# A change to a kernel

A Trainium2 kernel in Tile. Each change is traced through the code before it is run; then its result is given, and at the end why.

## The inputs

The reference program's inputs, by name, type and shape:

~~~text
L0_attn_u: float32 [4, 2048, 512]
L0_attn_W_omega: float32 [64, 512]
L0_attn_b_omega: float32 [64]
L0_attn_W_zeta: float32 [64, 512]
L0_attn_b_zeta: float32 [64]
L0_attn_W_B: float32 [128, 512]
L0_attn_b_B: float32 [128]
L0_attn_C: float32 [512, 128]
L0_attn_D_mat: float32 [512, 512]
L0_ffn_W_r: float32 [512, 512]
L0_ffn_W_k: float32 [512, 512]
L0_ffn_W_v: float32 [512, 512]
L0_ffn_mu_r: float32 [512]
L0_ffn_mu_k: float32 [512]
L0_c: float32 [4, 512]
L0_wmod: float32 [512, 3072]
~~~

## The kernel

This version passes the check below.

~~~python
from contextlib import ExitStack
import concourse.bass as bass
import concourse.tile as tile
from concourse import mybir
from concourse.bass import ts
from concourse.masks import make_identity
from concourse._compat import with_exitstack
F32 = mybir.dt.float32
AF = mybir.ActivationFunctionType
ALU = mybir.AluOpType
PSUM = bass.MemoryType.PSUM
DRAM = bass.MemoryType.DRAM
DT = 0.01
OMEGA_MIN = 0.0001
OMEGA_MAX = 100.0
GATE_MIN = 0.25
EPS = 1e-5
P = 128
B, T, D, M = 4, 2048, 512, 64
KC = D // P
W = 256
NT = W // P
Q = B // 2
L = 8
NB = T // W
NCH = W // L
QC = Q * NCH
SA, CM, CA, SB, CB = range(5)
class Unit:
    def __init__(self, i):
        self.s, self.b = divmod(i, B)
        self.t0 = self.s * W
        self.tag = f"{self.s}_{self.b}"
@with_exitstack
def adaln_layer_kernel(ctx: ExitStack, tc: tile.TileContext, x, x_t, c_t, wmod, w_gate, w_b, b_gate, b_f, c_mat, d_mat,
                       d_t, w_r, w_k, w_v, mu_r, mu_k, out):
    nc = tc.nc
    const = ctx.enter_context(tc.tile_pool(name="const", bufs=1))
    dram = ctx.enter_context(tc.tile_pool(name="dram", bufs=1, space=DRAM))
    ident = const.tile([P, P], F32, name="ident")
    make_identity(nc, ident)
    ctx.enter_context(tc.manual_schedule())
    ones = const.tile([P, P], F32, name="ones")
    neg_half = const.tile([P, NT], F32, name="neg_half")
    start = const.tile([P, 2, Q], F32, name="start")
    mod = const.tile([P, 5, KC, B], F32, name="mod")
    gb = const.tile([P, KC, B], F32, name="gb")
    d0 = const.tile([P, B, D], F32, name="d0")
    cg = const.tile([P, B, D], F32, name="cg")
    dg = const.tile([P, B, KC, D], F32, name="dg")
    wgb = const.tile([P, B, KC, 4 * M], F32, name="wgb")
    wvb = const.tile([P, B, KC, D], F32, name="wvb")
    bias = const.tile([P, 2, B], F32, name="bias")
    rs = const.tile([P, B, T // P], F32, name="rs")
    now_f = const.tile([P, B, 2, KC], F32, name="now_f")
    prev_f = const.tile([P, B, 2, KC], F32, name="prev_f")
    first_f = const.tile([P, B, 2, KC], F32, name="first_f")
    carry = const.tile([P, B, KC], F32, name="carry")
    wr = const.tile([P, KC, D], F32, name="wr")
    wk = const.tile([P, KC, D], F32, name="wk")
    bcol = const.tile([P, 2], F32, name="bcol")
    mus = const.tile([P, 2, KC], F32, name="mus")
    omus = const.tile([P, 2, KC], F32, name="omus")
    musm = const.tile([P, 2, KC], F32, name="musm")
    ga = const.tile([P, KC, B], F32, name="ga")
    off = const.tile([P, KC, B], F32, name="off")
    d0c = const.tile([P, KC, B], F32, name="d0c")
    spare = const.tile([P, 1], F32, name="spare")
    ct = const.tile([P, KC, B], F32, name="ct")
    sig = const.tile([P, KC, B], F32, name="sig")
    st = const.tile([P, KC, B], F32, name="st")
    p1 = ctx.enter_context(tc.tile_pool(name="p1", bufs=1))
    p2 = ctx.enter_context(tc.tile_pool(name="p2", bufs=2))
    p3 = ctx.enter_context(tc.tile_pool(name="p3", bufs=3))
    ps1 = ctx.enter_context(tc.tile_pool(name="ps1", bufs=1, space=PSUM))
    ps2 = ctx.enter_context(tc.tile_pool(name="ps2", bufs=2, space=PSUM))
    ps3 = ctx.enter_context(tc.tile_pool(name="ps3", bufs=3, space=PSUM))
    def room_transposed(u):
        return p3.tile([P, KC, W], F32, tag="xt", name=f"xt_{u.tag}")
    def load_transposed(u, t, queue=nc.sync):
        for n in range(NT):
            queue.dma_start(t[:, :, ts(n, P)], x_t[u.b, u.t0 // P + n])
    def load_natural(u, t, queue=nc.sync):
        queue.dma_start(t, x[u.b, u.t0 : u.t0 + W, :].rearrange("(n p) d -> p n d", p=P))
    def tile_stats(src, mv, name):
        stats = p2.tile([P, 6], F32, tag="stats", name=f"stats_{name}")
        nc.vector.bn_stats(stats, src)
        nc.vector.bn_aggr(mv, stats)
    y_of = {}
    class Part:
        def __init__(self, s, q0, nq, pre, f):
            self.s, self.q0, self.nq, self.qc = s, q0, nq, nq * NCH
            self.pre, self.f = (
                t.rearrange("p (j l q c) -> p j l q c", j=2, l=L, q=nq) for t in (pre, f)
            )
            self.tag = f"{s}_{q0}"
    parts_of = {}
    def part(s, q):
        if s not in parts_of:
            pre, f = (
                p2.tile([P, 2 * L * QC], F32, tag=tag, name=f"{tag}_{s}") for tag in ("pre", "f")
            )
            if s == 0:
                n = 2 * L * NCH
                parts_of[s] = [Part(s, h, 1, pre[:, ts(h, n)], f[:, ts(h, n)]) for h in range(Q)]
            else:
                parts_of[s] = [Part(s, 0, Q, pre, f)] * Q
        return parts_of[s][q]
    class Gates:
        def __init__(self, unit):
            self.u = unit
            self.r = rs[:, unit.b, unit.t0 // P : unit.t0 // P + NT]
        def load(self):
            self.xs = []
            for n in range(NT):
                t = p3.tile([P, D], F32, tag="xs", name=f"xs_{self.u.tag}_{n}")
                nc.sync.dma_start(t, x[self.u.b, self.u.t0 + n * P : self.u.t0 + (n + 1) * P, :])
                self.xs.append(t)
        def norm_dve(self):
            tag = self.u.tag
            mv = p2.tile([P, NT, 2], F32, tag="mv", name=f"mv_a{tag}")
            for n in range(NT):
                tile_stats(self.xs[n], mv[:, n, :], f"a{tag}_{n}")
            var = p2.tile([P, NT], F32, tag="var", name=f"var_{tag}")
            nc.vector.tensor_scalar_add(var, mv[:, :, 1], EPS)
            nc.gpsimd.tensor_tensor(self.r, var, neg_half, ALU.pow)
        def norm(self, junk=False):
            tag = self.u.tag
            mean = p2.tile([P, NT], F32, tag="nmean", name=f"nmean_{tag}")
            var = p2.tile([P, NT], F32, tag="var", name=f"var_{tag}")
            to = self.xs
            if junk:
                t = p1.tile([P, 2, W], F32, tag="g", name=f"junk_{tag}")
                to = [t.rearrange("p i w -> p (i w)")] * NT
            for n, (t, src) in enumerate(zip(to, self.xs)):
                nc.scalar.activation(t, src, AF.Identity, scale=-1.0 / D, accum_out=mean[:, n : n + 1])
            for n, (t, src) in enumerate(zip(to, self.xs)):
                nc.scalar.activation(
                    t, src if junk else t, AF.Square, scale=1.0 if junk else -float(D), bias=mean[:, n : n + 1],
                    accum_out=var[:, n : n + 1],
                )
            nc.gpsimd.tensor_scalar(var, var, 1.0 / D, EPS, ALU.mult, ALU.add)
            nc.gpsimd.tensor_tensor(self.r, var, neg_half, ALU.pow)
        def send(self, queue=nc.sync):
            self.row = dram.tile([W], F32, tag=f"st{self.u.tag}", name=f"st_{self.u.tag}")
            queue.dma_start(self.row.rearrange("(n p) -> p n", p=P), self.r)
        def load_t(self):
            self.xt = room_transposed(self.u)
            load_transposed(self.u, self.xt)
        def spread(self, queue=nc.sync):
            self.bc = p2.tile([P, W], F32, tag="bc", name=f"bc_{self.u.tag}")
            queue.dma_start(self.bc, self.row.unsqueeze(0).broadcast_to([P, W]))
        def diagonal(self, room):
            self.diag = room
            for n in range(NT):
                nc.vector.tensor_scalar_mul(self.diag[:, ts(n, P)], ident, self.r[:, n : n + 1])
        def spread_now(self):
            self.bc = p2.tile([P, W], F32, tag="bc", name=f"bc_{self.u.tag}")
            pb = ps3.tile([P, W], F32, tag="px", name=f"pb_{self.u.tag}")
            for n in range(NT):
                nc.tensor.matmul(pb[:, ts(n, P)], ones, self.diag[:, ts(n, P)], start=True, stop=True)
            nc.scalar.copy(self.bc, pb)
        def project(self):
            u = self.u
            b = u.b
            self.pg = ps1.tile([P, 2, W], F32, tag="pg", name=f"pg_{u.tag}")
            for i in range(2):
                for k in range(KC):
                    nc.tensor.matmul(
                        self.pg[:, i, :], wgb[:, b, k, ts(i, P)], self.xt[:, k, :], start=(k == 0), stop=(k == KC - 1)
                    )
        def multiply(self):
            self.g = p1.tile([P, 2, W], F32, tag="g", name=f"g_{self.u.tag}")
            nc.vector.tensor_mul(self.g, self.pg, self.bc.unsqueeze(1).broadcast_to([P, 2, W]))
        def deliver(self, share=False):
            u, g = self.u, self.g
            s, b = u.s, u.b
            q, hs = b // 2, slice((b % 2) * M, (b % 2) * M + M)
            to = part(s, q)
            for i, dst in enumerate((to.pre, to.f)):
                for j in range(2):
                    src = slice(j * M, j * M + M)
                    there = dst[hs, j, :, q - to.q0, :].rearrange("p l c -> p c l")
                    here = g[src, i, :].rearrange("p (c l) -> p c l", l=L)
                    if share and i == 1:
                        nc.vector.tensor_scalar_add(there, here, bias[src, i, b : b + 1])
                    else:
                        nc.scalar.activation(there, here, AF.Identity, bias=bias[src, i, b : b + 1])
    def scan(s, q=0):
        to = part(s, q)
        pre, f, nq, qc = to.pre, to.f, to.nq, to.qc
        n_soft = nq * W
        env = {}
        def place(pool, tag, name, n, width):
            return pool.tile([P, width], F32, tag=tag, name=f"{name}_{to.tag}")[:, :n]
        def soften_act():
            o, z = (pre[:, j].rearrange("p l q c -> p (l q c)") for j in range(2))
            t = env["t"] = place(p1, "soft", "soft", n_soft, Q * W)
            nc.scalar.activation(t, o, AF.Abs)
            nc.scalar.activation(t, t, AF.Exp, scale=-1.0)
            nc.scalar.activation(z, z, AF.Exp)
            nc.scalar.activation(t, t, AF.Ln, bias=1.0)
        def soften(lo, hi):
            t = env["t"][:, lo:hi]
            o, z = (pre[:, j].rearrange("p l q c -> p (l q c)")[:, lo:hi] for j in range(2))
            nc.vector.scalar_tensor_tensor(o, o, 0.0, t, ALU.max, ALU.add)
            nc.vector.tensor_scalar(o, o, OMEGA_MIN, OMEGA_MAX, ALU.max, ALU.min)
            nc.vector.scalar_tensor_tensor(o, o, DT, o, ALU.mult, ALU.mult)
            nc.vector.tensor_scalar(t, o, DT, 1.0, ALU.mult, ALU.add)
            nc.vector.scalar_tensor_tensor(z, z, 1.0, t, ALU.add, ALU.mult)
            nc.vector.reciprocal(z, z)
        def at(kind, l):
            return pre[:, kind, l].rearrange("p q c -> p (q c)")
        def both(l):
            return f[:, :, l].rearrange("p i q c -> p i (q c)")
        cols = []
        def chunk_step(l):
            new = place(p2, "new", f"new{l}", 6 * qc, 6 * QC).rearrange("p (i j n) -> p i j n", i=2, j=3)
            gl, al = at(0, l), at(1, l)
            if l == 0:
                nc.scalar.copy(new[:, 0, 0], al)
                nc.scalar.copy(new[:, 1, 1], al)
                nc.scalar.copy(new[:, :, 2], both(0))
                nc.vector.tensor_scalar_mul(new[:, 1, 0], al, DT)
                nc.vector.scalar_tensor_tensor(new[:, 0, 1], al, -1.0, gl, ALU.mult, ALU.mult)
                cols.append(new)
                return
            prev = cols[-1]
            uv = place(p1, "uv", f"uv{l}", 6 * qc, 6 * QC).rearrange("p (i j n) -> p i j n", i=2, j=3)
            gv = place(p1, "gv", f"gv{l}", 3 * qc, 3 * QC).rearrange("p (j n) -> p j n", j=3)
            nc.vector.tensor_mul(
                uv.rearrange("p i j n -> p (i j) n"),
                prev.rearrange("p i j n -> p (i j) n"),
                al.unsqueeze(1).broadcast_to([P, 6, qc]),
            )
            nc.vector.tensor_mul(gv, uv[:, 1], gl.unsqueeze(1).broadcast_to([P, 3, qc]))
            nc.vector.scalar_tensor_tensor(new[:, 1], uv[:, 0], DT, uv[:, 1], ALU.mult, ALU.add)
            nc.vector.tensor_sub(new[:, 0], uv[:, 0], gv)
            nc.vector.tensor_add(new[:, :, 2, :], new[:, :, 2, :], both(l))
            cols.append(new)
        levels = []
        def join(v):
            if v == 0:
                levels.append(cols[-1])
            low = levels[-1].rearrange("p i j (n two) -> p i j n two", two=2)
            n = qc >> (v + 1)
            early, late = low[:, :, :, :, 0], low[:, :, :, :, 1]
            up, tmp = (
                place(p1, tag, f"{tag}_{v}", 6 * n, width).rearrange("p (i j n) -> p i j n", i=2, j=3)
                for tag, width in ((f"up{v}", 6 * (QC >> (v + 1))), ("uptmp", 3 * QC))
            )
            for i, dst in enumerate((up, tmp)):
                nc.vector.tensor_mul(
                    dst,
                    early[:, i].unsqueeze(1).broadcast_to([P, 2, 3, n]),
                    late[:, :, i, :].unsqueeze(2).broadcast_to([P, 2, 3, n]),
                )
            nc.vector.tensor_add(
                up.rearrange("p i j n -> p (i j) n"),
                up.rearrange("p i j n -> p (i j) n"),
                tmp.rearrange("p i j n -> p (i j) n"),
            )
            nc.vector.tensor_add(up[:, :, 2, :], up[:, :, 2, :], late[:, :, 2, :])
            levels.append(up)
        def apply(dst, m, state, n):
            pr = place(p1, "pr", f"pr{len(levels)}", 4 * n, 2 * QC).rearrange("p (i j n) -> p i j n", i=2, j=2)
            nc.vector.tensor_mul(pr, m[:, :, 0:2], state.unsqueeze(1).broadcast_to([P, 2, 2, n]))
            nc.vector.tensor_add(pr[:, :, 0, :], pr[:, :, 0, :], pr[:, :, 1, :])
            nc.vector.tensor_add(dst, pr[:, :, 0, :], m[:, :, 2])
        def fall_start():
            sts = env["sts"] = place(p1, "sts", "sts", 2 * qc, 2 * QC).rearrange("p (i n) -> p i n", i=2)
            sc = sts.rearrange("p i (q c) -> p i q c", q=nq)
            state = start[:, :, to.q0 : to.q0 + nq]
            nc.vector.tensor_copy(sc[:, :, :, 0], state)
            apply(state, levels.pop(), sc[:, :, :, 0], nq)
        def fall():
            m = levels.pop().rearrange("p i j (n two) -> p i j n two", two=2)[:, :, :, :, 0]
            n = qc >> (len(levels) + 1)
            step = qc // n
            by = env["sts"].rearrange("p i (n r) -> p i n r", r=step)
            apply(by[:, :, :, step // 2], m, by[:, :, :, 0], n)
        def state_step(l):
            prev = env["sts"] if l == 0 else both(l - 1)
            now = both(l)
            uv, uf = (
                place(p1, tag, f"{tag}_{l}", 2 * qc, 2 * QC).rearrange("p (i n) -> p i n", i=2) for tag in ("uv2", "uf2")
            )
            gv = place(p1, "gv2", f"gv2_{l}", qc, QC)
            nc.vector.tensor_mul(uv, prev, at(1, l).unsqueeze(1).broadcast_to([P, 2, qc]))
            nc.vector.tensor_mul(gv, uv[:, 1], at(0, l))
            nc.vector.tensor_add(uf, uv, now)
            nc.vector.tensor_sub(now[:, 0], uf[:, 0], gv)
            nc.vector.scalar_tensor_tensor(now[:, 1], uv[:, 0], DT, uf[:, 1], ALU.mult, ALU.add)
        def by_batch():
            if s not in y_of:
                y_of[s] = p2.tile([P, B, W], F32, tag="y", name=f"y_{s}")
            for q in range(nq):
                for i in range(2):
                    t = pre[:, i].rearrange("p l q c -> p (l q c)")[:, ts(q, W)]
                    nc.scalar.copy(t.rearrange("p (c l) -> p l c", l=L), f[:, i, :, q, :])
                    for r in range(2):
                        nc.sync.dma_start(y_of[s][ts(i, M), 2 * (to.q0 + q) + r, :], t[ts(r, M), :])
        depth = NCH.bit_length() - 1
        part_cost = 1.0 if nq == Q else 0.58
        steps = (
            [(lambda h=h: soften(h * W, (h + 1) * W), 3.5) for h in range(nq)]
            + [(lambda l=l: chunk_step(l), (1.8 if l else 0.7) * part_cost) for l in range(L)]
            + [(lambda v=v: join(v), 1.0 * part_cost) for v in range(depth)]
            + [(fall_start, 0.8 * part_cost)]
            + [(fall, 0.6 * part_cost) for v in range(depth)]
            + [(lambda l=l: state_step(l), 1.25 * part_cost) for l in range(L)]
        )
        return [(soften_act, 0), None] + steps + [None, (by_batch, 0)]
    class Finish:
        def __init__(self, unit):
            self.u, self.tag = unit, f"c{unit.tag}"
        def room(self):
            self.x = p3.tile([P, NT, D], F32, tag="x", name=f"x_{self.u.tag}")
        def load(self):
            u = self.u
            if not hasattr(self, "x"):
                self.room()
                load_natural(u, self.x)
            if not hasattr(self, "h"):
                self.h = room_transposed(u)
                load_transposed(u, self.h)
        def shift(self):
            xt = self.x
            nc.gpsimd.tensor_tensor(xt, xt, d0[:, self.u.b, :].unsqueeze(1).broadcast_to([P, NT, D]), ALU.add)
        def direct(self, n):
            u = self.u
            pd = ps3.tile([P, D], F32, tag="px", name=f"pd_{self.tag}_{n}")
            for k in range(KC):
                nc.tensor.matmul(pd, self.h[:, k, ts(n, P)], dg[:, u.b, k, :], start=(k == 0), stop=(k == KC - 1))
            return pd
        def add_direct(self, n, pd):
            u, xt = self.u, self.x[:, n, :]
            r = rs[:, u.b, u.t0 // P + n : u.t0 // P + n + 1]
            nc.vector.scalar_tensor_tensor(xt, pd, r, xt, ALU.mult, ALU.add)
        def products(self):
            self.pd = [self.direct(n) for n in range(NT)]
        def add_products(self):
            for n in range(NT):
                self.add_direct(n, self.pd[n])
        pd = None
        row = None
        def states(self, n):
            u = self.u
            pc = ps3.tile([P, D], F32, tag="px", name=f"pc_{self.tag}_{n}")
            if self.row is not None:
                pick = ident[:B, u.b : u.b + 1].broadcast_to([B, P])
                nc.tensor.matmul(pc, pick, self.row, start=True, stop=False)
            nc.tensor.matmul(pc, y_of[u.s][:, u.b, ts(n, P)], cg[:, u.b, :], start=(self.row is None), stop=True)
            return pc
        def attend(self, between):
            xt = self.x
            mv = p2.tile([P, NT, 2], F32, tag="mv", name=f"mv_{self.tag}")
            for n in range(NT):
                pd = self.direct(n) if self.pd is None else None
                pc = self.states(n)
                if pd is not None:
                    self.add_direct(n, pd)
                nc.vector.tensor_add(xt[:, n, :], xt[:, n, :], pc)
                tile_stats(xt[:, n, :], mv[:, n, :], f"{self.tag}_{n}")
                if n == 0:
                    between()
            rstd = p2.tile([P, NT], F32, tag="rstd", name=f"rstd_{self.tag}")
            nmr = p2.tile([P, NT], F32, tag="nmr", name=f"nmr_{self.tag}")
            nc.vector.tensor_scalar_add(rstd, mv[:, :, 1], EPS)
            nc.vector.tensor_scalar_mul(nmr, mv[:, :, 0], -1.0)
            nc.gpsimd.tensor_tensor(rstd, rstd, neg_half, ALU.pow)
            nc.gpsimd.tensor_tensor(nmr, nmr, rstd, ALU.mult)
            self.xn = p1.tile([P, NT, D], F32, tag="xn", name=f"xn_{self.tag}")
            for n in range(NT):
                nc.scalar.activation(
                    self.xn[:, n, :], xt[:, n, :], AF.Identity, bias=nmr[:, n : n + 1], scale=rstd[:, n : n + 1]
                )
        def mix(self, between):
            xn, b = self.xn, self.u.b
            mixed = self.mixed = p1.tile([P, 2, KC, W], F32, tag="mixed", name=f"mixed_{self.tag}")
            edge = p2.tile([P, 2, KC], F32, tag="edge", name=f"edge_{self.tag}")
            if self.u.s == 0:
                nc.gpsimd.tensor_copy(edge, first_f[:, b])
            else:
                nc.gpsimd.tensor_tensor(
                    edge, prev_f[:, b], carry[:, b, :].unsqueeze(1).broadcast_to([P, 2, KC]), ALU.mult
                )
            pts = []
            for g in range(KC // 2):
                pt = ps2.tile([P, 2, W], F32, tag="pt", name=f"pt_{self.tag}_{g}")
                for j in range(2):
                    for n in range(NT):
                        nc.tensor.transpose(pt[:, j, ts(n, P)], xn[:, n, ts(2 * g + j, P)], ident)
                pts.append(pt)
            for i in (1, 0):
                for k in (0, 2, 1, 3):
                    pt, m = pts[k // 2][:, k % 2, :], mixed[:, i, k, :]
                    nc.scalar.activation(
                        m, pt, AF.Identity, bias=mod[:, SB, k, b : b + 1], scale=now_f[:, b, i, k : k + 1]
                    )
                    nc.vector.scalar_tensor_tensor(
                        m[:, 1:], pt[:, : W - 1], prev_f[:, b, i, k : k + 1], m[:, 1:], ALU.mult, ALU.add
                    )
                nc.gpsimd.tensor_tensor(mixed[:, i, :, 0], mixed[:, i, :, 0], edge[:, i, :], ALU.add)
                if i == 1:
                    between()
            for g, pt in enumerate(pts):
                nc.vector.tensor_copy(carry[:, b, 2 * g : 2 * g + 2], pt[:, :, W - 1])
        def key(self):
            mixed = self.mixed
            act = self.act = p1.tile([P, KC, W], F32, tag="act", name=f"act_{self.tag}")
            for e in range(KC // 2):
                pk = ps2.tile([P, 2, W], F32, tag="pm", name=f"pk_{self.tag}_{e}")
                for j in range(2):
                    for k in range(KC):
                        nc.tensor.matmul(
                            pk[:, j, :], wk[:, k, ts(2 * e + j, P)], mixed[:, 1, k, :],
                            start=(k == 0), stop=(k == KC - 1),
                        )
                a = act[:, 2 * e : 2 * e + 2, :]
                nc.scalar.activation(a, pk, AF.Relu)
                nc.scalar.activation(a, a, AF.Square)
        def receptance(self):
            mixed = self.mixed
            self.r = []
            for n in range(NT):
                pr = ps2.tile([P, D], F32, tag="pm", name=f"pr_{self.tag}_{n}")
                for k in range(KC):
                    nc.tensor.matmul(pr, mixed[:, 0, k, ts(n, P)], wr[:, k, :], start=(k == 0), stop=(k == KC - 1))
                r = p2.tile([P, D], F32, tag="r", name=f"r_{self.tag}_{n}")
                nc.scalar.activation(r, pr, AF.Sigmoid)
                self.r.append(r)
        def value(self, between):
            act, xt, u = self.act, self.x, self.u
            for n in range(NT):
                pv = ps2.tile([P, D], F32, tag="pm", name=f"pv_{self.tag}_{n}")
                for k in range(KC):
                    nc.tensor.matmul(pv, act[:, k, ts(n, P)], wvb[:, u.b, k, :], start=(k == 0), stop=(k == KC - 1))
                r = self.r[n]
                nc.vector.tensor_mul(r, pv, r)
                nc.vector.tensor_add(r, r, xt[:, n, :])
                nc.sync.dma_start(out[u.b, u.t0 + n * P : u.t0 + (n + 1) * P, :], r)
                if n == 0:
                    between()
    fin = [Finish(Unit(i)) for i in range(NB * B)]
    gts = [Gates(Unit(i)) for i in range(NB * B)]
    def wmod_to(dst, j, pieces=1):
        n = KC // pieces
        for h in range(pieces):
            nc.sync.dma_start(
                dst[:, h * n : (h + 1) * n, :],
                wmod[h * n * P : (h + 1) * n * P, ts(j, D)].rearrange("(k p) n -> p k n", p=P),
            )
        return dst
    def weights_to(dst, src, queue):
        queue.dma_start(dst, src.rearrange("(k p) n -> p k n", p=P))
    side = []
    def take(budget):
        if side and side[0] is None:
            side.pop(0)
        while side and side[0] is not None and budget > 0:
            f, cost = side.pop(0)
            f()
            budget -= cost
    for f in fin[:3]:
        f.room()
    for i in (0, 2, 1):
        gts[i].xt = room_transposed(gts[i].u)
    fin[0].h, fin[1].h = gts[0].xt, gts[1].xt
    for i in range(3):
        gts[i].xs = [fin[i].x[:, n, :] for n in range(NT)]
    def load_both(i):
        load_natural(gts[i].u, fin[i].x)
        load_transposed(gts[i].u, gts[i].xt)
    wraw = p1.tile([P, KC, 2, 2 * M], F32, tag="xn", name="wraw")
    mixed_room = p1.tile([P, 2, KC, W], F32, tag="mixed", name="dt_room")
    dt = mixed_room.rearrange("p i k w -> p (i k w)").rearrange("p (k n) -> p k n", k=KC)
    dn, wn = wr, wvb[:, 3]
    room = p2.tile([P, B, W], F32, tag="y", name="room").rearrange("p b w -> p (b w)")
    cn = room[:, :D].rearrange("p (k n) -> p k n", k=KC)
    d0row = room[:B, D:]
    nc.sync.dma_start(ct, c_t.rearrange("(k p) b -> p k b", p=P))
    wm_ca = wmod_to(wvb[:, 0], 1, pieces=4)
    for i, src in enumerate((w_gate, w_b)):
        weights_to(wraw[:, :, i, :], src, nc.scalar)
    nc.scalar.dma_start(bcol[:, 0], b_gate.rearrange("j m -> (j m)"))
    nc.scalar.dma_start(bcol[:, 1], b_f.rearrange("j m -> (j m)"))
    for i, mu in enumerate((mu_r, mu_k)):
        nc.scalar.dma_start(mus[:, i, :], mu.rearrange("(k p) -> p k", p=P))
    nc.vector.memset(ones, 1.0)
    nc.vector.memset(neg_half, -0.5)
    nc.vector.memset(start, 0.0)
    nc.scalar.activation(sig, ct, AF.Sigmoid)
    nc.vector.tensor_mul(st, ct, sig)
    load_both(0)
    wm_sa = wmod_to(wvb[:, 1], 0)
    load_both(1)
    wm_ga = wmod_to(wvb[:, 2], 2)
    def mod_cols(wm, name):
        pt = ps2.tile([P, KC, B], F32, tag="pt", name=name)
        for e in range(KC):
            for k in range(KC):
                nc.tensor.matmul(pt[:, e, :], wm[:, k, ts(e, P)], st[:, k, :], start=(k == 0), stop=(k == KC - 1))
        return pt
    def gate_cols(dst, pt, name):
        sgn = const.tile([P, KC, B], F32, name=f"sgn{name}")
        nc.vector.tensor_scalar(sgn, pt, 0.0, 2.0, ALU.is_ge, ALU.mult)
        nc.vector.tensor_scalar_sub(sgn, sgn, 1.0)
        nc.vector.tensor_mul(dst, pt, sgn)
        nc.vector.tensor_scalar_max(dst, dst, GATE_MIN)
        nc.vector.tensor_mul(dst, dst, sgn)
    def shared_products(b):
        pw = ps2.tile([P, 4 * M], F32, tag="pm", name=f"pw{b}")
        for k in range(KC):
            nc.tensor.matmul(
                pw, mod[:, CM, k, b : b + 1].broadcast_to([P, P]), wraw[:, k].rearrange("p i n -> p (i n)"),
                start=(k == 0), stop=(k == KC - 1),
            )
        return pw
    def shared_weights(b, pw):
        for k in range(KC):
            nc.vector.scalar_tensor_tensor(
                wgb[:, b, k, :], wraw[:, k].rearrange("p i n -> p (i n)"), mod[:, CA, k, b : b + 1], pw,
                ALU.mult, ALU.subtract,
            )
    def pick(dst, row, b):
        nc.tensor.matmul(dst, ident[:B, b : b + 1].broadcast_to([B, P]), row, start=True, stop=True)
    def d_scaled(b):
        pc = ps3.tile([P, D], F32, tag="px", name=f"pca{b}")
        pick(pc, carow[:B, :], b)
        nc.vector.tensor_mul(dg[:, b], dn, pc.unsqueeze(1).broadcast_to([P, KC, D]))
    class Turn:
        def __init__(self, dst, src, scale, b, shift=None, name=""):
            self.dst, self.src, self.scale, self.b, self.shift, self.name = dst, src, scale, b, shift, name
        def rows(self):
            for e in range(KC):
                a, b = self.dst[:, e, :], self.b
                if self.shift is None:
                    nc.scalar.mul(a, self.src[:, e, :], self.scale[:, e, b : b + 1])
                else:
                    nc.scalar.activation(
                        a, self.src[:, e, :], AF.Identity, scale=self.scale[:, e, b : b + 1],
                        bias=self.shift[:, e, b : b + 1],
                    )
        def turn(self):
            self.pts = [
                ps2.tile([P, D], F32, tag="pt" if k < 2 else "pm", name=f"turn_{self.name}{self.b}_{k}")
                for k in range(KC)
            ]
            for k, pt in enumerate(self.pts):
                for e in range(KC):
                    nc.tensor.transpose(pt[:, ts(e, P)], self.dst[:, e, ts(k, P)], ident)
        def keep(self):
            for k, pt in enumerate(self.pts):
                nc.scalar.copy(self.dst[:, k, :], pt)
    class TurnC:
        def __init__(self, b):
            self.b = b
            self.nat = cg[:, b, :].rearrange("p (k n) -> p k n", k=KC)
        def rows(self):
            for e in range(KC):
                nc.scalar.mul(self.nat[:, e, :], cn[:, e, :], ga[:, e, self.b : self.b + 1])
        def turn(self):
            self.pt = ps2.tile([P, D], F32, tag="pt", name=f"turn_c{self.b}")
            for e in range(KC):
                nc.tensor.transpose(self.pt[:, ts(e, P)], self.nat[:, e, :], ident)
        def keep(self):
            nc.scalar.copy(cg[:, self.b, :], self.pt)
    def shift_factors():
        nc.gpsimd.tensor_scalar(omus, mus, -1.0, 1.0, ALU.mult, ALU.add)
        nc.gpsimd.tensor_scalar(musm, mus, 1.0, 0.0, ALU.subtract, ALU.add)
        for b in range(B):
            scale = mod[:, CB, :, b].unsqueeze(1).broadcast_to([P, 2, KC])
            shift = mod[:, SB, :, b].unsqueeze(1).broadcast_to([P, 2, KC])
            nc.gpsimd.tensor_tensor(now_f[:, b], mus, scale, ALU.mult)
            nc.gpsimd.tensor_tensor(prev_f[:, b], omus, scale, ALU.mult)
            nc.gpsimd.tensor_tensor(first_f[:, b], musm, shift, ALU.mult)
    def shift_rows():
        for b in range(B):
            pr = ps3.tile([P, D], F32, tag="px", name=f"pd0_{b}")
            pick(pr, d0row, b)
            nc.scalar.copy(d0[:, b, :], pr)
    pr = ps2.tile([P, D], F32, tag="pm", name="pca_rows")
    for k in range(KC):
        nc.tensor.matmul(pr[:B, :], st[:, k, :], wm_ca[:, k, :], start=(k == 0), stop=(k == KC - 1))
    carow = p2.tile([P, D], F32, tag="r", name="carow")
    nc.scalar.activation(carow[:B, :], pr[:B, :], AF.Identity, bias=1.0)
    nc.scalar.activation(spare, neg_half[:, :1], AF.Exp)
    weights_to(dn, d_mat, nc.scalar)
    weights_to(dt, d_t, nc.scalar)
    weights_to(cn, c_mat, nc.scalar)
    weights_to(wn, w_v, nc.scalar)
    pt = ps2.tile([P, KC, B], F32, tag="pt", name="pca_cols")
    for k in range(KC):
        nc.tensor.transpose(pt[:, k, :], carow[:B, ts(k, P)], ident[:B, :B])
    nc.vector.tensor_copy(mod[:, CA], pt)
    nc.vector.tensor_scalar_mul(mod[:, CM], mod[:, CA], 1.0 / D)
    gts[0].norm_dve()
    for b in range(2):
        shared_weights(b, shared_products(b))
    gts[0].diagonal(cg[:, 0, :W])
    gts[0].spread_now()
    nc.vector.tensor_copy(mod[:, SA], mod_cols(wm_sa, "psa"))
    load_natural(gts[2].u, fin[2].x)
    load_transposed(gts[2].u, gts[2].xt)
    gts[3].load()
    gts[3].xt = p1.tile([P, KC, W], F32, tag="act", name="xt_3")
    load_transposed(gts[3].u, gts[3].xt)
    wm_cb = wmod_to(wvb[:, 0], 4)
    pb = ps2.tile([P, 2, B], F32, tag="pt", name="pbias")
    for i in range(2):
        for k in range(KC):
            nc.tensor.matmul(pb[:, i, :], wraw[:, k, i, :], mod[:, SA, k, :], start=(k == 0), stop=(k == KC - 1))
    gts[1].norm_dve()
    nc.vector.tensor_add(bias, pb, bcol.unsqueeze(2).broadcast_to([P, 2, B]))
    gts[1].diagonal(cg[:, 1, :W])
    gts[0].project()
    gts[0].multiply()
    gts[0].deliver(share=True)
    gts[1].spread_now()
    gts[1].project()
    wm_sb = wmod_to(wvb[:, 1], 3)
    weights_to(wk, w_k, nc.sync)
    gts[1].multiply()
    gts[1].deliver(share=True)
    side += scan(0, 0)
    take(0.1)
    d_scaled(0)
    d_scaled(1)
    take(3.4)
    pmean = ps3.tile([P, KC, 2, B], F32, tag="px", name="pmean")
    for e in range(KC):
        for k in range(KC):
            nc.tensor.matmul(
                pmean[:, e], dt[:, k, ts(e, P)], mod[:, SA : CM + 1, k, :], start=(k == 0), stop=(k == KC - 1)
            )
    pt = mod_cols(wm_ga, "pga")
    wm_gb = wmod_to(wvb[:, 2], 5)
    for i in (2, 3):
        gts[i].norm(junk=(i == 2))
        gts[i].send(nc.gpsimd)
    gate_cols(ga, pt, "a")
    nc.vector.tensor_mul(d0c, pmean[:, :, 0, :], ga)
    nc.vector.scalar_tensor_tensor(off, pmean[:, :, 1, :], -1.0, ga, ALU.mult, ALU.mult)
    turn_d = [Turn(dg[:, b], dg[:, b], ga, b, off, "d") for b in range(B)]
    turn_c = [TurnC(b) for b in range(B)]
    turn_v = [Turn(wvb[:, b], wn, gb, b, None, "v") for b in range(B)]
    pt = mod_cols(wm_cb, "pcb")
    turn_d[0].rows()
    turn_c[0].rows()
    take(1.6)
    nc.vector.tensor_scalar_add(mod[:, CB], pt, 1.0)
    turn_d[0].turn()
    turn_d[0].keep()
    pt = mod_cols(wm_sb, "psb")
    turn_c[0].turn()
    turn_c[0].keep()
    xt45 = wvb[:, 1].rearrange("p k d -> p (k d)").rearrange("p (i k w) -> p i k w", i=2, k=KC)
    gts[4].load()
    for i in (4, 5):
        gts[i].xt = xt45[:, i - 4]
        load_transposed(gts[i].u, gts[i].xt)
    take(4.5)
    nc.vector.tensor_copy(mod[:, SB], pt)
    shift_factors()
    gts[2].spread(nc.gpsimd)
    gts[3].spread(nc.gpsimd)
    pws = [shared_products(b) for b in (2, 3)]
    pr = ps2.tile([P, D], F32, tag="pt", name="pd0row")
    for e in range(KC):
        nc.tensor.transpose(pr[:B, ts(e, P)], d0c[:, e, :], ident)
    nc.scalar.copy(d0row, pr[:B, :])
    for f in fin[:B]:
        f.row = d0row
    pt = mod_cols(wm_gb, "pgb")
    xt67 = wvb[:, 2].rearrange("p k d -> p (k d)").rearrange("p (i k w) -> p i k w", i=2, k=KC)
    gts[5].load()
    for i in (6, 7):
        gts[i].xt = xt67[:, i - 6]
        load_transposed(gts[i].u, gts[i].xt)
    gts[4].norm()
    gts[4].send(nc.gpsimd)
    fin[0].products()
    turn_d[1].rows()
    turn_c[1].rows()
    take(7)
    gate_cols(gb, pt, "b")
    take(100)
    take(1)
    gts[5].norm()
    gts[5].send(nc.gpsimd)
    gts[6].load()
    shared_weights(2, pws[0])
    shared_weights(3, pws[1])
    fin[0].add_products()
    turn_v[0].rows()
    turn_d[1].turn()
    turn_d[1].keep()
    turn_c[1].turn()
    turn_c[1].keep()
    d_scaled(2)
    fin[0].attend(lambda: None)
    gts[2].project()
    gts[2].multiply()
    gts[2].deliver()
    gts[4].spread(nc.gpsimd)
    gts[3].project()
    gts[3].multiply()
    gts[5].spread(nc.gpsimd)
    d_scaled(3)
    weights_to(wr, w_r, nc.sync)
    gts[8].load_t()
    fin[0].mix(lambda: None)
    gts[4].project()
    turn_v[0].turn()
    gts[3].deliver()
    side += scan(0, 1)
    take(0.1)
    turn_v[0].keep()
    gts[4].multiply()
    gts[4].deliver()
    gts[6].norm()
    gts[6].send(nc.gpsimd)
    gts[7].load()
    def gates(j):
        gts[j].project()
        gts[j].multiply()
        gts[j].deliver()
    for i, f in enumerate(fin):
        at = i % B
        ahead = fin[i + 1] if i + 1 < len(fin) else None
        late = i == B - 1
        if at == B - 1:
            take(100)
        if i == 1:
            take(100)
        elif i != 2 and i + 2 < len(fin):
            fin[i + 2].load()
        if i >= 2 and i + 10 < len(gts):
            gts[i + 10].load()
        if late:
            turn_v[3].rows()
        f.key()
        turns = []
        if i == 0:
            gates(5)
            gts[6].spread(nc.gpsimd)
            gts[7].norm()
            gts[7].send(nc.gpsimd)
            gts[8].load()
            gts[8].norm()
            gts[8].send()
            turns = [turn_d[2], turn_c[2]]
        if i == 1:
            take(1)
            gates(7)
            gts[8].spread()
            gts[9].spread()
            gts[10].norm()
            gts[10].send()
            turns = [turn_d[3], turn_c[3], turn_v[1]]
        if i == 2:
            gates(9)
            fin[4].load()
            turns = [turn_v[2]]
        for t in turns:
            t.rows()
        if i >= 2 and i + 9 < len(gts):
            gts[i + 9].norm()
            gts[i + 9].send()
        if i == 0:
            a, a2, b_, c = 4.0, 0.6, 5.0, 4.0
        elif i == 1:
            a, a2, b_, c = 0, 0, 5.0, 3.0
        elif i == 2:
            a, a2, b_, c = 5.5, 1.2, 5.0, 4.0
        elif at == B - 2:
            left = sum(e[1] for e in side if e)
            a, a2, b_, c = 0.45 * left, 0.11 * left, 0.33 * left, 0.11 * left
        else:
            a, a2, b_, c = 5.5, 1.2, 4.0, 1.2
        if late:
            take(1)
            f.receptance()
            turn_v[3].turn()
            turn_v[3].keep()
            ahead.products()
            gates(11)
            ahead.add_products()
            f.value(lambda: None)
            ahead.attend(lambda: None)
            ahead.mix(fin[i + 2].shift)
            gts[i + 9].load_t()
            gts[i + 9].spread()
        else:
            take(a)
            if ahead:
                ahead.attend(lambda: take(a2))
            if i == 1:
                side += scan(1)
                take(0.1)
            take(b_)
            for t in turns:
                t.turn()
                t.keep()
            f.receptance()
            if i == 1:
                shift_rows()
            if ahead:
                ahead.mix(fin[i + 2].shift if B <= i + 2 < len(fin) else lambda: None)
            if i == 0:
                gates(6)
                gts[7].spread(nc.gpsimd)
                gts[9].load()
                gts[9].norm()
                gts[9].send()
                gts[9].load_t()
                gts[10].load()
            elif i == 1:
                gates(8)
                fin[3].load()
                gts[10].load_t()
                gts[10].spread()
                gts[11].load()
            else:
                if i + 9 < len(gts):
                    gts[i + 9].load_t()
                    gts[i + 9].spread()
                if i + 8 < len(gts):
                    gates(i + 8)
            f.value(lambda: take(c))
        if at == B - 1 and i + 8 < len(gts):
            assert not side
            side += scan(i // B + 2)
            take(0.1)
_OUT = ((B, T, D), "float32")
def kernel(**inputs):
    import numpy as _np
    import concourse.bacc as _bacc
    import concourse.tile as _tile
    from concourse import mybir as _mybir
    from concourse.bass_utils import run_bass_kernel_spmd as _run
    g = {k: _np.asarray(v) for k, v in inputs.items()}
    laid = {
        "x": g["L0_attn_u"],
        "x_t": g["L0_attn_u"].reshape(B, T // P, P, KC, P).transpose(0, 1, 4, 3, 2),
        "c_t": g["L0_c"].T,
        "wmod": g["L0_wmod"],
        "w_gate": _np.concatenate([g["L0_attn_W_omega"], g["L0_attn_W_zeta"]], axis=0).T,
        "w_b": g["L0_attn_W_B"].T,
        "b_gate": _np.stack([g["L0_attn_b_omega"], g["L0_attn_b_zeta"]]),
        "b_f": g["L0_attn_b_B"].reshape(2, M),
        "c_mat": g["L0_attn_C"],
        "d_mat": g["L0_attn_D_mat"],
        "d_t": g["L0_attn_D_mat"].T,
        "w_r": g["L0_ffn_W_r"].T,
        "w_k": g["L0_ffn_W_k"].T,
        "w_v": g["L0_ffn_W_v"],
        "mu_r": g["L0_ffn_mu_r"],
        "mu_k": g["L0_ffn_mu_k"],
    }
    nc = _bacc.Bacc("TRN2", target_bir_lowering=False, num_devices=1)
    arrays, args = {}, []
    for name, a in laid.items():
        a = _np.ascontiguousarray(a)
        arrays[f"in_{name}_dram"] = a
        args.append(nc.dram_tensor(f"in_{name}_dram", a.shape, _mybir.dt.from_np(a.dtype), kind="ExternalInput").ap())
    dt = _mybir.dt.from_np(_np.dtype(_OUT[1]))
    args.append(nc.dram_tensor("out_0_dram", _OUT[0], dt, kind="ExternalOutput").ap())
    with _tile.TileContext(nc) as tc:
        adaln_layer_kernel(tc, *args)
    r = _run(nc, [arrays], core_ids=[0])
    return r.results[0]["out_0_dram"]
~~~

## The check

Each version is built for the chip and then run in the instruction-level simulator with its race detector on. The run must end, and the outputs must be finite and agree with the reference within bounds. A version can fail by a data race, a semaphore race, a deadlock, NaN or inf, wrong values, a read of memory that it has not written, or a refusal by the build. The simulator fills memory that was never written with NaN and refuses most reads of bytes that still belong to an earlier tile. Tile gives a tile its slot at its first write; tiles of one tag take their slots in the order in which the code first writes them, while other ready work may be reordered; a deadlock over slots is found when the kernel is built.

## Change 1, to the kernel above

~~~diff
--- before.py
+++ after.py
@@ -43,7 +43,8 @@
     ones = const.tile([P, P], F32, name="ones")
     neg_half = const.tile([P, NT], F32, name="neg_half")
     start = const.tile([P, 2, Q], F32, name="start")
-    mod = const.tile([P, 5, KC, B], F32, name="mod")
+    mod_by_piece = const.tile([P, KC, 5, B], F32, name="mod")
+    mod = mod_by_piece.rearrange("p k i b -> p i k b")
     gb = const.tile([P, KC, B], F32, name="gb")
     d0 = const.tile([P, B, D], F32, name="d0")
     cg = const.tile([P, B, D], F32, name="cg")
@@ -66,6 +67,7 @@
     off = const.tile([P, KC, B], F32, name="off")
     d0c = const.tile([P, KC, B], F32, name="d0c")
     spare = const.tile([P, 1], F32, name="spare")
+    carow = const.tile([B, D], F32, name="carow")
     ct = const.tile([P, KC, B], F32, name="ct")
     sig = const.tile([P, KC, B], F32, name="sig")
     st = const.tile([P, KC, B], F32, name="st")
@@ -218,9 +220,10 @@
             new = place(p2, "new", f"new{l}", 6 * qc, 6 * QC).rearrange("p (i j n) -> p i j n", i=2, j=3)
             gl, al = at(0, l), at(1, l)
             if l == 0:
-                nc.scalar.copy(new[:, 0, 0], al)
-                nc.scalar.copy(new[:, 1, 1], al)
-                nc.scalar.copy(new[:, :, 2], both(0))
+                copy = nc.vector.tensor_copy if s == 0 else nc.scalar.copy
+                copy(new[:, 0, 0], al)
+                copy(new[:, 1, 1], al)
+                copy(new[:, :, 2], both(0))
                 nc.vector.tensor_scalar_mul(new[:, 1, 0], al, DT)
                 nc.vector.scalar_tensor_tensor(new[:, 0, 1], al, -1.0, gl, ALU.mult, ALU.mult)
                 cols.append(new)
@@ -483,24 +486,36 @@
     wm_ca = wmod_to(wvb[:, 0], 1, pieces=4)
     for i, src in enumerate((w_gate, w_b)):
         weights_to(wraw[:, :, i, :], src, nc.scalar)
-    nc.scalar.dma_start(bcol[:, 0], b_gate.rearrange("j m -> (j m)"))
-    nc.scalar.dma_start(bcol[:, 1], b_f.rearrange("j m -> (j m)"))
-    for i, mu in enumerate((mu_r, mu_k)):
-        nc.scalar.dma_start(mus[:, i, :], mu.rearrange("(k p) -> p k", p=P))
     nc.vector.memset(ones, 1.0)
     nc.vector.memset(neg_half, -0.5)
     nc.vector.memset(start, 0.0)
     nc.scalar.activation(sig, ct, AF.Sigmoid)
     nc.vector.tensor_mul(st, ct, sig)
+    nc.scalar.dma_start(bcol[:, 0], b_gate.rearrange("j m -> (j m)"))
+    nc.scalar.dma_start(bcol[:, 1], b_f.rearrange("j m -> (j m)"))
+    for i, mu in enumerate((mu_r, mu_k)):
+        nc.scalar.dma_start(mus[:, i, :], mu.rearrange("(k p) -> p k", p=P))
     load_both(0)
     wm_sa = wmod_to(wvb[:, 1], 0)
     load_both(1)
+    weights_to(dn, d_mat, nc.sync)
+    weights_to(dt, d_t, nc.sync)
     wm_ga = wmod_to(wvb[:, 2], 2)
-    def mod_cols(wm, name):
-        pt = ps2.tile([P, KC, B], F32, tag="pt", name=name)
-        for e in range(KC):
-            for k in range(KC):
-                nc.tensor.matmul(pt[:, e, :], wm[:, k, ts(e, P)], st[:, k, :], start=(k == 0), stop=(k == KC - 1))
+    def rows_of(left, right, n, name):
+        pr = ps2.tile([P, D], F32, tag="pm", name=f"rows_{name}")
+        for k in range(KC):
+            nc.tensor.matmul(pr[:n, :], left(k), right[:, k, :], start=(k == 0), stop=(k == KC - 1))
+        return pr[:n, :]
+    def mod_rows(wm, name, to=None, plus=0.0):
+        pr = rows_of(lambda k: st[:, k, :], wm, B, name)
+        row = p2.tile([P, D], F32, tag="r", name=f"row_{name}")[:B, :] if to is None else to
+        nc.scalar.activation(row, pr, AF.Identity, bias=plus)
+        return row
+    def turned(row, name):
+        n = row.shape[0]
+        pt = ps2.tile([P, KC, n], F32, tag="pt", name=f"cols_{name}")
+        for k in range(KC):
+            nc.tensor.transpose(pt[:, k, :], row[:, ts(k, P)], ident[:n, :n])
         return pt
     def gate_cols(dst, pt, name):
         sgn = const.tile([P, KC, B], F32, name=f"sgn{name}")
@@ -525,9 +540,11 @@
             )
     def pick(dst, row, b):
         nc.tensor.matmul(dst, ident[:B, b : b + 1].broadcast_to([B, P]), row, start=True, stop=True)
-    def d_scaled(b):
+    def scale_rows(b):
         pc = ps3.tile([P, D], F32, tag="px", name=f"pca{b}")
-        pick(pc, carow[:B, :], b)
+        pick(pc, carow, b)
+        return pc
+    def d_scaled(b, pc):
         nc.vector.tensor_mul(dg[:, b], dn, pc.unsqueeze(1).broadcast_to([P, KC, D]))
     class Turn:
         def __init__(self, dst, src, scale, b, shift=None, name=""):
@@ -580,19 +597,9 @@
             pr = ps3.tile([P, D], F32, tag="px", name=f"pd0_{b}")
             pick(pr, d0row, b)
             nc.scalar.copy(d0[:, b, :], pr)
-    pr = ps2.tile([P, D], F32, tag="pm", name="pca_rows")
-    for k in range(KC):
-        nc.tensor.matmul(pr[:B, :], st[:, k, :], wm_ca[:, k, :], start=(k == 0), stop=(k == KC - 1))
-    carow = p2.tile([P, D], F32, tag="r", name="carow")
-    nc.scalar.activation(carow[:B, :], pr[:B, :], AF.Identity, bias=1.0)
+    mod_rows(wm_ca, "ca", carow, 1.0)
     nc.scalar.activation(spare, neg_half[:, :1], AF.Exp)
-    weights_to(dn, d_mat, nc.scalar)
-    weights_to(dt, d_t, nc.scalar)
-    weights_to(cn, c_mat, nc.scalar)
-    weights_to(wn, w_v, nc.scalar)
-    pt = ps2.tile([P, KC, B], F32, tag="pt", name="pca_cols")
-    for k in range(KC):
-        nc.tensor.transpose(pt[:, k, :], carow[:B, ts(k, P)], ident[:B, :B])
+    pt = turned(carow, "ca")
     nc.vector.tensor_copy(mod[:, CA], pt)
     nc.vector.tensor_scalar_mul(mod[:, CM], mod[:, CA], 1.0 / D)
     gts[0].norm_dve()
@@ -600,105 +607,118 @@
         shared_weights(b, shared_products(b))
     gts[0].diagonal(cg[:, 0, :W])
     gts[0].spread_now()
-    nc.vector.tensor_copy(mod[:, SA], mod_cols(wm_sa, "psa"))
+    pw = shared_products(2)
+    row = mod_rows(wm_sa, "sa")
+    shared_weights(2, pw)
     load_natural(gts[2].u, fin[2].x)
     load_transposed(gts[2].u, gts[2].xt)
+    wm_gb = wmod_to(wvb[:, 0], 5)
+    weights_to(cn, c_mat, nc.sync)
+    wm_cb = wmod_to(wvb[:, 1], 4)
     gts[3].load()
     gts[3].xt = p1.tile([P, KC, W], F32, tag="act", name="xt_3")
     load_transposed(gts[3].u, gts[3].xt)
-    wm_cb = wmod_to(wvb[:, 0], 4)
+    gts[0].project()
+    gts[1].norm_dve()
+    gts[1].diagonal(cg[:, 1, :W])
+    nc.vector.tensor_copy(mod[:, SA], turned(row, "sa"))
+    pcs = [scale_rows(0)]
     pb = ps2.tile([P, 2, B], F32, tag="pt", name="pbias")
     for i in range(2):
         for k in range(KC):
             nc.tensor.matmul(pb[:, i, :], wraw[:, k, i, :], mod[:, SA, k, :], start=(k == 0), stop=(k == KC - 1))
-    gts[1].norm_dve()
+    gts[0].multiply()
     nc.vector.tensor_add(bias, pb, bcol.unsqueeze(2).broadcast_to([P, 2, B]))
-    gts[1].diagonal(cg[:, 1, :W])
-    gts[0].project()
-    gts[0].multiply()
     gts[0].deliver(share=True)
+    pcs.append(scale_rows(1))
     gts[1].spread_now()
     gts[1].project()
-    wm_sb = wmod_to(wvb[:, 1], 3)
-    weights_to(wk, w_k, nc.sync)
+    d_scaled(0, pcs[0])
     gts[1].multiply()
     gts[1].deliver(share=True)
     side += scan(0, 0)
     take(0.1)
-    d_scaled(0)
-    d_scaled(1)
+    wm_sb = wmod_to(wvb[:, 2], 3)
+    weights_to(wk, w_k, nc.sync)
+    weights_to(wn, w_v, nc.sync)
+    d_scaled(1, pcs[1])
+    gts[2].norm_dve()
+    gts[2].send(nc.gpsimd)
+    pc = scale_rows(2)
     take(3.4)
-    pmean = ps3.tile([P, KC, 2, B], F32, tag="px", name="pmean")
-    for e in range(KC):
-        for k in range(KC):
-            nc.tensor.matmul(
-                pmean[:, e], dt[:, k, ts(e, P)], mod[:, SA : CM + 1, k, :], start=(k == 0), stop=(k == KC - 1)
-            )
-    pt = mod_cols(wm_ga, "pga")
-    wm_gb = wmod_to(wvb[:, 2], 5)
-    for i in (2, 3):
-        gts[i].norm(junk=(i == 2))
-        gts[i].send(nc.gpsimd)
-    gate_cols(ga, pt, "a")
+    pr = rows_of(lambda k: mod_by_piece[:, k, SA : CM + 1, :].rearrange("p i b -> p (i b)"), dt, 2 * B, "mean")
+    row = p2.tile([P, D], F32, tag="r", name="row_mean")[: 2 * B, :]
+    nc.scalar.copy(row, pr)
+    rowa = mod_rows(wm_ga, "ga")
+    pmean = turned(row, "mean").rearrange("p k (i b) -> p k i b", i=2)
+    pta = turned(rowa, "ga")
+    pw = shared_products(3)
+    gts[3].norm()
+    gts[3].send(nc.gpsimd)
+    take(0.5)
+    gate_cols(ga, pta, "a")
     nc.vector.tensor_mul(d0c, pmean[:, :, 0, :], ga)
     nc.vector.scalar_tensor_tensor(off, pmean[:, :, 1, :], -1.0, ga, ALU.mult, ALU.mult)
     turn_d = [Turn(dg[:, b], dg[:, b], ga, b, off, "d") for b in range(B)]
     turn_c = [TurnC(b) for b in range(B)]
     turn_v = [Turn(wvb[:, b], wn, gb, b, None, "v") for b in range(B)]
-    pt = mod_cols(wm_cb, "pcb")
     turn_d[0].rows()
     turn_c[0].rows()
-    take(1.6)
-    nc.vector.tensor_scalar_add(mod[:, CB], pt, 1.0)
+    row = mod_rows(wm_gb, "gb")
+    turn_d[1].rows()
+    turn_c[1].rows()
+    ptb = turned(row, "gb")
+    row = mod_rows(wm_cb, "cb")
+    take(2)
+    gate_cols(gb, ptb, "b")
     turn_d[0].turn()
     turn_d[0].keep()
-    pt = mod_cols(wm_sb, "psb")
+    pt = turned(row, "cb")
     turn_c[0].turn()
     turn_c[0].keep()
+    row = mod_rows(wm_sb, "sb")
+    take(2.2)
+    nc.vector.tensor_scalar_add(mod[:, CB], pt, 1.0)
+    turn_v[0].rows()
+    turn_d[1].turn()
+    turn_d[1].keep()
+    pt = turned(row, "sb")
+    turn_c[1].turn()
+    turn_c[1].keep()
     xt45 = wvb[:, 1].rearrange("p k d -> p (k d)").rearrange("p (i k w) -> p i k w", i=2, k=KC)
     gts[4].load()
     for i in (4, 5):
         gts[i].xt = xt45[:, i - 4]
         load_transposed(gts[i].u, gts[i].xt)
-    take(4.5)
+    take(2.2)
     nc.vector.tensor_copy(mod[:, SB], pt)
     shift_factors()
     gts[2].spread(nc.gpsimd)
     gts[3].spread(nc.gpsimd)
-    pws = [shared_products(b) for b in (2, 3)]
     pr = ps2.tile([P, D], F32, tag="pt", name="pd0row")
     for e in range(KC):
         nc.tensor.transpose(pr[:B, ts(e, P)], d0c[:, e, :], ident)
     nc.scalar.copy(d0row, pr[:B, :])
     for f in fin[:B]:
         f.row = d0row
-    pt = mod_cols(wm_gb, "pgb")
     xt67 = wvb[:, 2].rearrange("p k d -> p (k d)").rearrange("p (i k w) -> p i k w", i=2, k=KC)
     gts[5].load()
     for i in (6, 7):
         gts[i].xt = xt67[:, i - 6]
         load_transposed(gts[i].u, gts[i].xt)
+    turn_v[0].turn()
+    turn_v[0].keep()
     gts[4].norm()
     gts[4].send(nc.gpsimd)
     fin[0].products()
-    turn_d[1].rows()
-    turn_c[1].rows()
-    take(7)
-    gate_cols(gb, pt, "b")
     take(100)
     take(1)
     gts[5].norm()
     gts[5].send(nc.gpsimd)
     gts[6].load()
-    shared_weights(2, pws[0])
-    shared_weights(3, pws[1])
+    shared_weights(3, pw)
     fin[0].add_products()
-    turn_v[0].rows()
-    turn_d[1].turn()
-    turn_d[1].keep()
-    turn_c[1].turn()
-    turn_c[1].keep()
-    d_scaled(2)
+    d_scaled(2, pc)
     fin[0].attend(lambda: None)
     gts[2].project()
     gts[2].multiply()
@@ -707,16 +727,14 @@
     gts[3].project()
     gts[3].multiply()
     gts[5].spread(nc.gpsimd)
-    d_scaled(3)
+    d_scaled(3, scale_rows(3))
     weights_to(wr, w_r, nc.sync)
     gts[8].load_t()
     fin[0].mix(lambda: None)
     gts[4].project()
-    turn_v[0].turn()
     gts[3].deliver()
     side += scan(0, 1)
     take(0.1)
-    turn_v[0].keep()
     gts[4].multiply()
     gts[4].deliver()
     gts[6].norm()
@@ -756,7 +774,7 @@
             gates(7)
             gts[8].spread()
             gts[9].spread()
-            gts[10].norm()
+            gts[10].norm_dve()
             gts[10].send()
             turns = [turn_d[3], turn_c[3], turn_v[1]]
         if i == 2:
@@ -812,7 +830,7 @@
                 gates(6)
                 gts[7].spread(nc.gpsimd)
                 gts[9].load()
-                gts[9].norm()
+                gts[9].norm_dve()
                 gts[9].send()
                 gts[9].load_t()
                 gts[10].load()
~~~

### Trace

1. The diff in order.
 - `mod` becomes a view of `mod_by_piece`, [P, KC, 5, B]; size stays 320 bytes.
 - `carow` moves from p2 tag "r" to a const tile [B, D], 2048 bytes per partition.
 - `chunk_step(0)` copies run on VectorE when `s == 0`.
 - The loads of `bcol` and `mus` come after the sigmoid; `dn`, `dt`, `cn`, `wn` move to the sync queue at new places.
 - `mod_cols` is replaced by `rows_of`/`mod_rows` (PSUM "pm", SBUF "r") and `turned` (PSUM "pt").
 - `d_scaled` is split from `scale_rows` (PSUM "px").
 - The modulation pieces get new rooms in `wvb`: gb to 0, cb to 1, sb to 2.
 - `shared_products(2)` and `(3)` move; `pw` of 3 stays held until `shared_weights(3, pw)`.
 - `turn_d[1]`, `turn_c[1]` and `turn_v[0]` move ahead of `fin[0].products()`.
 - Units 2, 9 and 10 use `norm_dve`.

2. `mod` layout. `mod[:, CA]` is [P, KC, B] with steps 20 and 1, the shape of `pt`. `mod_by_piece[:, k, SA : CM + 1, :]` covers indices 0 and 1 of the piece axis, so `p (i b)` is 8 contiguous floats. As the stationary operand it gives 8 output rows, matching `pr[:n, :]` with n = 2*B = 8. CM is written by `tensor_scalar_mul(mod[:, CM], mod[:, CA], 1.0 / D)` and SA by `tensor_copy(mod[:, SA], turned(row, "sa"))`, both ahead of the "mean" matmuls. Closed.

3. `turned`. For "mean", n = 8: `pt` is [P, 4, 8], the identity is `ident[:8, :8]`, and `rearrange("p k (i b) -> p k i b", i=2)` restores `[:, :, 0, :]` for SA and `[:, :, 1, :]` for CM. Columns are i*4 + b in both places. Closed.

4. Space. Const with `carow` and 32-byte rounding of small tiles: 119616. p1: 27360. p2: 2 × 17120 = 34240. p3: 3 × 10240 = 30720. Total 211936. The Trainium skill's SBUF page gives about 208 KiB usable, 212992 bytes, so roughly 1056 remain. Any scratch of `make_identity` is in an unseen line. PSUM is unchanged: pg 1, pt 2, pm 2, px 3 banks, 8 in all.

5. "px" slots. Order: pb_0, pca0, pca1, pb_1, pca2, then pd_c0_0 and pd_c0_1. pb_0 is released by `nc.scalar.copy(self.bc, pb)` before pb_1. pca0 ends at `d_scaled(0, pcs[0])`, pca1 at `d_scaled(1, pcs[1])`. At `fin[0].products()` pca2 plus two pd tiles fill 3 slots. `add_products` and `d_scaled(2, pc)` free them before `attend`. Closed.

6. "pt" slots. `pmean` and `pta` hold both; `gate_cols(ga, pta, "a")`, `d0c` and `off` read them before `turned(row, "gb")`. `ptb` is read by `gate_cols(gb, ptb, "b")` before `turn_d[0].turn()` takes two. The cb tile is read by `tensor_scalar_add(mod[:, CB], pt, 1.0)` before `turn_d[1].turn()`. The sb tile and one `turn_c[1]` tile share the two slots. Closed.

7. "pm" slots. `pw = shared_products(3)` takes one, and its last reader, `shared_weights(3, pw)`, comes after `take(100)`. Does `turn_d[0].turn()` still fit? Its k = 2 and k = 3 tiles both carry "pm", so k = 3 needs either pw's slot or the k = 2 slot. `keep` for k = 2 writes `dst[:, 2, :]`, which the k = 3 transposes read through `self.dst[:, e, ts(k, P)]`; since `dst` is overwritten in place, that copy must follow them. So only `shared_weights(3, pw)` can free a slot. That instruction has its inputs (`wraw`, `mod[:, CA]`, `pw`) ready early. If the builder runs ready VectorE work ahead of a blocked instruction, it runs and the slot opens. If `manual_schedule` pins VectorE to written order, `tensor_scalar_add(mod[:, CB], pt, 1.0)` stands ahead of it, and its `pt` comes from TensorE work behind the blocked transposes, which is a cycle. What `manual_schedule` pins is not in the printed lines. A possible deadlock, not a certain one.

8. The rooms in `wvb`, one at a time.
 - Room 0: `wm_ca` is read by `mod_rows(wm_ca, "ca", carow, 1.0)`; `wm_gb = wmod_to(wvb[:, 0], 5)` comes later; gb is read by `mod_rows(wm_gb, "gb")`; `turn_v[0].rows()` writes after that. Closed.
 - Room 1: `row = mod_rows(wm_sa, "sa")` precedes `wm_cb = wmod_to(wvb[:, 1], 4)`; cb is read by `mod_rows(wm_cb, "cb")` before the `xt45` loads. Closed.
 - Room 2: `wm_ga = wmod_to(wvb[:, 2], 2)` at the head. Who reads it, and when? The only reader is `rowa = mod_rows(wm_ga, "ga")`. Ahead of that line, right after scan(0, 0) and `take(0.1)`, stands `wm_sb = wmod_to(wvb[:, 2], 3)`. Between the two there are only the `wk` and `wn` loads, `d_scaled(1, pcs[1])`, unit 2's norm and send, `scale_rows(2)`, `take(3.4)` and the "mean" rows.

9. Room 2 followed through. `wmod_to` returns its `dst`, so `wm_ga` and `wm_sb` are two names for the same bytes, `wvb[:, 2]`. In written order: write of columns 1024..1535 (j = 2), write of columns 1536..2047 (j = 3), read as "ga", and later read as "sb". Tile's dependences follow that order: the second DMA is ordered after the first, and the ga matmuls after the second. So `rows_ga` is `st` times the shift piece, not the gate piece. No race exists, because each pair is ordered; the bytes are written and finite; no reordering can place the read before a write on which it depends.

10. Consequence. `gate_cols(ga, pta, "a")` clamps these to magnitude at least 0.25, and they stay finite. `ga` scales `d0c`, `off`, every `turn_d` row and every `turn_c` row, hence `dg`, `cg` and `d0` in all batches and windows. The gate of the first branch is another set of columns than the reference uses, so the whole output differs. In the passing code `mod_cols(wm_ga, "pga")` stood before the overwrite of room 2 by gb; that order is now gone.

11. Remaining places. `wn` in `wvb[:, 3]` is loaded before `turn_v[0].rows()`, and `gb` is ready from `gate_cols(gb, ptb, "b")`. The "r" rows are used by their transposes within two slots. VectorE copies in `chunk_step(0)` read SBUF with legal shapes. `norm_dve` on unit 2 reads `fin[2].x` slices without writing them. For units 9 and 10 it reads the loaded `xs`. All closed.

12. Weighing. The overwritten `wm_ga` gives finite wrong numbers on every schedule that builds. The "pm" slot held by `pw` would stop the build first only if VectorE's written order is fixed, which the printed lines do not establish. The certain fault ranks first: wrong values are expected, with a deadlock over "pm" as the second possibility.

Verdict before the run: it gives wrong values (chance of passing: 3 in 100).

### Result

The version deadlocked.

~~~text
DeadlockException: Deadlock detected!
Tile turn_d0_3_448 (needed by I-461, InstMatmult from kernel.py::569) is waiting for a slot of tag 'pm' of pool 'ps2' (bufs=2); all of that tag's slots are held by pw3_351, turn_d0_2_447.
Tile xs_1_1_1_606 (needed by I-607, InstDMACopy from kernel.py::119) is waiting for a slot of tag 'xs' of pool 'p3' (bufs=3); all of that tag's slots are held by xs_1_0_0_551, xs_1_0_1_553, xs_1_1_0_604.
If the tiles on a line above must be live at the same time, raise bufs= for their tag or give some of them another tag.
  line 888, in kernel: with _tile.TileContext(nc) as tc:
~~~

## Trying a fix

Step 7 found it: `turn_d0_3_448` waits for "pm", whose slots are `pw3_351` and `turn_d0_2_447`. The `xs` line likely follows from the same stall. One repair is to read `pw` before `turn_d[0].turn()`. Steps 8 and 9's overwritten `wm_ga` needs the load of `wm_sb` moved too.

~~~diff
--- before.py
+++ after.py
@@ -639,5 +639,4 @@
     side += scan(0, 0)
     take(0.1)
-    wm_sb = wmod_to(wvb[:, 2], 3)
     weights_to(wk, w_k, nc.sync)
     weights_to(wn, w_v, nc.sync)
@@ -651,4 +650,5 @@
     nc.scalar.copy(row, pr)
     rowa = mod_rows(wm_ga, "ga")
+    wm_sb = wmod_to(wvb[:, 2], 3)
     pmean = turned(row, "mean").rearrange("p k (i b) -> p k i b", i=2)
     pta = turned(rowa, "ga")
@@ -672,4 +672,5 @@
     take(2)
     gate_cols(gb, ptb, "b")
+    shared_weights(3, pw)
     turn_d[0].turn()
     turn_d[0].keep()
@@ -717,5 +718,4 @@
     gts[5].send(nc.gpsimd)
     gts[6].load()
-    shared_weights(3, pw)
     fin[0].add_products()
     d_scaled(2, pc)
~~~

Both "pm" slots are free when `turn_d[0].turn()` starts, and the one beside `pw` serves gb and cb in turn. The shift piece enters `wvb[:, 2]` after the ga matmuls and is read before `xt67`. In written order every slot is released before its next tile. No tile is added, so step 4's margin of about 1056 bytes stays, with the scratch of `make_identity` the main unknown. A pass is expected. Chance of passing: 88 in 100.

The patched version passed the check.

The run confirms that the build gets past both slots and that the values agree; not run on a chip. Neither move was tested alone, so the `wm_sb` half is argued from the code. The patch cures the slot cycle. It gives up the early load of `wm_sb`, and `shared_weights(3, pw)` no longer waits behind the rest of the scan. The forecast's "every slot is released before its next tile" is false: in written order `gts[5].load()` precedes `gts[4].norm()`, which frees its "xs" slot. In change 1 that norm stood on ScalarE behind `turn_d[0].keep()`, so the `xs` line of the message follows from the "pm" line.

## Why change 1 failed

A tag with two slots can carry a held tile past a user of one slot, as with `rows_gb` and `rows_cb`, but not past `turn()`, whose two "pm" tiles must be live together. That count is in the code and the message. In the first passing kernel both `pws` were made after `turn_d[0].keep()` and consumed before `turn_d[1].turn()`.

For `wvb[:, 2]`, the rule is that a read sees the last write before it in written order, and Tile's dependences keep that order.

On a chip. The build stops while the instructions are being ordered, so no program exists and nothing reaches a chip.

The trace in hindsight. Step 7 found the full cycle but closed it as "A possible deadlock, not a certain one", and step 12 ranked it below the values. It assumed that `shared_weights(3, pw)` might run ahead of a blocked VectorE instruction. The printed `ctx.enter_context(tc.manual_schedule())`, in a kernel whose `take(budget)` calls interleave work by hand, spoke for written order; and a slot cycle stops the build before any value exists, so it had to rank first if it held.

The sums of step 4 recount to the same 211936 bytes. Steps 8 to 10 are right by the code that `wm_sb` overwrites `wm_ga` before "ga" is read, though no run showed the wrong values.

To carry over. When a change under `manual_schedule` moves the first write of a pool tile earlier, or its last reader later, count its tag's slots up to the written place of its last reader, and check whether that reader stands behind work that needs the same slots.
